# Raw five-engine kernel for a post-LN recurrent block with gated FFN: folded weights, pipelined 16-step blocks, semaphore hand-offs and double-buffered output stores

A Trainium2 kernel in raw Bass, reviewed for correctness before it was run.

## The reference

~~~python
import numpy as np
import jax
import jax.numpy as jnp
def _softmax(x, axis=-1):
    return jax.nn.softmax(x, axis=axis)
def _gelu(x):
    return jax.nn.gelu(x, approximate=True)
def _silu(x):
    return jax.nn.silu(x)
def _sigmoid(x):
    return jax.nn.sigmoid(x)
def _layernorm(x, axis=-1, eps=1e-05):
    m = jnp.mean(x, axis=axis, keepdims=True)
    v = jnp.var(x, axis=axis, keepdims=True)
    return (x - m) / jnp.sqrt(v + eps)
def _scatter_add(tgt, idx, src, axis=0):
    return tgt.at[idx].add(src)
def _segment_sum(src, seg, n):
    return jax.ops.segment_sum(src, seg, n)
kernel_name = 'mk_seq_postln_d1_jaxref_r8_d81b5e'
def setup_inputs(seed: int=0):
    np.random.seed(seed)
    _w = jnp.asarray
    def _L0_attn_setup():
        import jax, jax.numpy as jnp
        import numpy as np
        D_MODEL = 128
        D_STATE = 128
        BATCH = 8
        SEQ = 512
        key = jax.random.key(seed)
        ks = jax.random.split(key, 10)
        s = 0.1
        return {'x': jax.random.normal(ks[0], (BATCH, SEQ, D_MODEL), dtype=jnp.float32), 'Wi': jax.random.normal(ks[1], (D_STATE, D_MODEL), dtype=jnp.float32) * 0.02, 'bi': jnp.zeros((D_STATE,), dtype=jnp.float32), 'Ws': jax.random.normal(ks[2], (D_STATE, D_MODEL), dtype=jnp.float32) * 0.02, 'bs': jnp.zeros((D_STATE,), dtype=jnp.float32), 'Wo': jax.random.normal(ks[3], (D_MODEL, D_STATE), dtype=jnp.float32) * 0.02, 'bo': jnp.zeros((D_MODEL,), dtype=jnp.float32), 'A': jax.random.normal(ks[4], (D_STATE, D_STATE), dtype=jnp.float32) * s, 'B': jax.random.normal(ks[5], (D_STATE, D_STATE), dtype=jnp.float32) * s, 'C': jax.random.normal(ks[6], (D_STATE, D_STATE), dtype=jnp.float32) * s}
    _L0_attn_in = _L0_attn_setup()
    def _L0_ffn_setup():
        import jax, jax.numpy as jnp
        import numpy as np
        DIM = 128
        HIDDEN = 384
        SCALE = 1.0 / 127.0
        def _dequant(w_int, dtype):
            return w_int.astype(dtype) * jnp.asarray(SCALE, dtype)
        key = jax.random.key(seed)
        k_x, k_g, k_u, k_d = jax.random.split(key, 4)
        x = jax.random.normal(k_x, (4, 256, DIM), dtype=jnp.float32)
        w_gate = jax.random.randint(k_g, (HIDDEN, DIM), -127, 128, dtype=jnp.int32)
        w_up = jax.random.randint(k_u, (HIDDEN, DIM), -127, 128, dtype=jnp.int32)
        w_down = jax.random.randint(k_d, (DIM, HIDDEN), -127, 128, dtype=jnp.int32)
        return {'x': x, 'w_gate': w_gate, 'w_up': w_up, 'w_down': w_down}
    _L0_ffn_in = _L0_ffn_setup()
    _d = {'L0_attn_x': _L0_attn_in['x'], 'L0_attn_Wi': _L0_attn_in['Wi'], 'L0_attn_bi': _L0_attn_in['bi'], 'L0_attn_Ws': _L0_attn_in['Ws'], 'L0_attn_bs': _L0_attn_in['bs'], 'L0_attn_Wo': _L0_attn_in['Wo'], 'L0_attn_bo': _L0_attn_in['bo'], 'L0_attn_A': _L0_attn_in['A'], 'L0_attn_B': _L0_attn_in['B'], 'L0_attn_C': _L0_attn_in['C'], 'L0_ffn_w_gate': _L0_ffn_in['w_gate'], 'L0_ffn_w_up': _L0_ffn_in['w_up'], 'L0_ffn_w_down': _L0_ffn_in['w_down']}
    _x0 = _d['L0_attn_x']
    _d['L0_attn_x'] = jax.random.normal(jax.random.fold_in(jax.random.key(seed), 1), (8, 512, 128), dtype=_x0.dtype)
    del _x0
    return _d
def reference(L0_attn_x, L0_attn_Wi, L0_attn_bi, L0_attn_Ws, L0_attn_bs, L0_attn_Wo, L0_attn_bo, L0_attn_A, L0_attn_B, L0_attn_C, L0_ffn_w_gate, L0_ffn_w_up, L0_ffn_w_down):
    def _L0_attn_ref(x, Wi, bi, Ws, bs, Wo, bo, A, B, C):
        import jax, jax.numpy as jnp
        import numpy as np
        D_MODEL = 128
        D_STATE = 128
        BATCH = 8
        SEQ = 512
        u = jnp.einsum('bsd,nd->bsn', x, Wi) + bi
        sp = jnp.einsum('bsd,nd->bsn', x, Ws) + bs
        def step(state, inp):
            u_t, sp_t = inp
            state = jnp.tanh(state @ A.T + u_t @ B.T) + sp_t
            y_t = state @ C.T
            return (state, y_t)
        state0 = jnp.zeros((x.shape[0], A.shape[0]), dtype=x.dtype)
        _, ys = jax.lax.scan(step, state0, (u.transpose(1, 0, 2), sp.transpose(1, 0, 2)))
        ys = ys.transpose(1, 0, 2)
        out = jnp.einsum('bsn,dn->bsd', ys, Wo) + bo
        return out
    def _L0_ffn_ref(x, w_gate, w_up, w_down):
        import jax, jax.numpy as jnp
        import numpy as np
        DIM = 128
        HIDDEN = 384
        SCALE = 1.0 / 127.0
        def _dequant(w_int, dtype):
            return w_int.astype(dtype) * jnp.asarray(SCALE, dtype)
        wg = _dequant(w_gate, x.dtype)
        wu = _dequant(w_up, x.dtype)
        wd = _dequant(w_down, x.dtype)
        gate = jnp.einsum('bsd,hd->bsh', x, wg)
        up = jnp.einsum('bsd,hd->bsh', x, wu)
        h = jax.nn.silu(gate) * up
        return jnp.einsum('bsh,dh->bsd', h, wd)
    x = L0_attn_x
    x = _layernorm(x + _L0_attn_ref(x, L0_attn_Wi, L0_attn_bi, L0_attn_Ws, L0_attn_bs, L0_attn_Wo, L0_attn_bo, L0_attn_A, L0_attn_B, L0_attn_C), axis=-1)
    x = _layernorm(x + _L0_ffn_ref(x, L0_ffn_w_gate, L0_ffn_w_up, L0_ffn_w_down), axis=-1)
    return x
_drawn_inputs = setup_inputs
def setup_inputs(seed=0):
    import zlib
    import numpy as np
    out = dict(_drawn_inputs(seed))
    spreads = {'L0_attn_bi': (0.0, 0.1), 'L0_attn_bs': (0.0, 0.1), 'L0_attn_bo': (0.0, 0.1)}
    factors = {}
    for name, (base, spread) in spreads.items():
        noise = np.random.default_rng([zlib.crc32(name.encode()), seed]).standard_normal(out[name].shape)
        drawn = base * np.exp(spread * noise) if base else spread * noise
        out[name] = jnp.asarray(drawn.astype(out[name].dtype))
    for name, factor in factors.items():
        out[name] = (out[name] * factor).astype(out[name].dtype)
    return out
~~~

## The kernel

A first version; none has passed the check yet.

The kernel folds the state-space weights so that each time step needs one small matmul into a preloaded PSUM bank and one tanh. The mixing projection, both layer norms and the gated FFN of earlier blocks run in the gaps of that chain. The sequence is cut into 32 blocks of 16 steps by 8 batches. Every engine runs its own loop, and counting semaphores order the engines. Results leave through a two-slot `y` buffer with one store per block.

~~~python
import concourse.bass as bass
from concourse import mybir
from contextlib import ExitStack
BATCH, SEQ, D, HIDDEN = 8, 512, 128, 384
STEPS = 16
BLK = STEPS * BATCH
NBLK = SEQ // STEPS
HT = HIDDEN // D
EPS = 1e-5
SCALE = 1.0 / 127.0
RSQRT_MAGIC = 0x5F3759DF - 0x40000000 - 0x00400000
NEWTON = 3
X_CHUNKS = [(0, 256), (256, 1024), (1024, 4096)]
def post_ln_recurrent_block(nc, x_t, w_chain, w_out, bo_row, w_gate_up, w_down, out):
    fp32, int32 = mybir.dt.float32, mybir.dt.int32
    ALU = mybir.AluOpType
    TANH = mybir.ActivationFunctionType.Tanh
    ctx = ExitStack()
    with ctx:
        def sb(name, shape, dt=fp32):
            return ctx.enter_context(nc.sbuf_tensor(name, shape, dt))
        def bank(name):
            return ctx.enter_context(nc.psum_tensor(name, [128, 512], fp32))
        def sem(name):
            return ctx.enter_context(nc.semaphore(name))
        x_sb = sb("x_sb", [D, SEQ * BATCH])
        wc = sb("wc", [D, 4 * D + 2])
        A_T, B_T, Wi, Ws = (wc[:, i * D:(i + 1) * D] for i in range(4))
        bs_col, bi_col = wc[:, 4 * D:4 * D + 1], wc[:, 4 * D + 1:4 * D + 2]
        wo = sb("wo", [D, 2 * D])
        C, Wo_T = wo[:, 0:D], wo[:, D:2 * D]
        bo_sb = sb("bo_sb", [1, D])
        wgu_int = sb("wgu_int", [D, 2 * HIDDEN], int32)
        wd_int = sb("wd_int", [D, HT * D], int32)
        wgu = sb("wgu", [D, 2 * HIDDEN])
        wd = sb("wd", [D, HT * D])
        prev_x_T = sb("prev_x_T", [D, 2 * D])
        AWs_T, BWi_T = prev_x_T[:, 0:D], prev_x_T[:, D:2 * D]
        WoC_T = sb("WoC_T", [D, D])
        mix_x_T = sb("mix_x_T", [D, D])
        bias_rows = sb("bias_rows", [1, 3 * D])
        Abs_row, Bbi_row, z_bias = (bias_rows[0:1, i * D:(i + 1) * D] for i in range(3))
        out_bias = sb("out_bias", [BLK, D])
        bs_wide = sb("bs_wide", [D, BLK])
        ones = sb("ones", [128, BLK])
        ident = sb("ident", [128, 128])
        x_blk = sb("x_blk", [D, 2, BLK])
        h = sb("h", [D, 2, BLK])
        v1 = sb("v1", [BLK, D])
        x1 = sb("x1", [BLK, 2, D])
        x1_T = sb("x1_T", [D, BLK])
        th = sb("th", [D, HT, BLK])
        gt = sb("gt", [D, HT, BLK])
        hid = sb("hid", [D, HT, BLK])
        v2 = sb("v2", [BLK, D])
        y = sb("y", [BLK, 2, D])
        stats = sb("stats", [BLK, 2, 6])
        mv = sb("mv", [BLK, 2, 2])
        rs = sb("rs", [BLK, 2, 3])
        pre = [bank("pre_even"), bank("pre_odd")]
        mix_ps, x1T_ps, gate_ps, up_ps, down_ps = (
            bank(n) for n in ("mix_ps", "x1T_ps", "gate_ps", "up_ps", "down_ps"))
        setup_ps = bank("setup_ps")
        wc_loaded, wo_loaded, ffn_loaded = sem("wc_loaded"), sem("wo_loaded"), sem("ffn_loaded")
        x_loaded = [sem(f"x_loaded{i}") for i in range(len(X_CHUNKS))]
        consts_ready = sem("consts_ready")
        products = sem("products")
        folded = sem("folded")
        weights_ready = sem("weights_ready")
        x_blk_ready = sem("x_blk_ready")
        x_blk_used = sem("x_blk_used")
        z_ready = sem("z_ready")
        h_ready = sem("h_ready")
        mix_ready, mix_taken = sem("mix_ready"), sem("mix_taken")
        x1_ready = sem("x1_ready")
        x1T_ready, x1T_copied = sem("x1T_ready"), sem("x1T_copied")
        gate_ready, up_ready = sem("gate_ready"), sem("up_ready")
        th_ready = sem("th_ready")
        hid_ready = sem("hid_ready")
        down_ready, down_taken = sem("down_ready"), sem("down_taken")
        y_ready, y_stored = sem("y_ready"), sem("y_stored")
        dve_step = sem("dve_step")
        LAST = NBLK - 1
        block = ctx.enter_context(nc.Block())
        @block.sync
        def _(sp):
            sp.dma_start(wc[:], w_chain[:, :]).then_inc(wc_loaded, 16)
            for i in (1, 2):
                a, b = X_CHUNKS[i]
                sp.dma_start(x_sb[:, a:b], x_t[:, a:b]).then_inc(x_loaded[i], 16)
            def store(k, parity):
                sp.wait_ge(y_ready, k + 1)
                sp.dma_start(out[bass.ds(k * BLK, BLK), :], y[:, parity, :]).then_inc(y_stored, 16)
            with nc.sync.Fori(0, NBLK // 2) as j:
                store(j * 2, 0)
                store(j * 2 + 1, 1)
            sp.wait_ge(y_stored, 16 * NBLK)
        @block.gpsimd
        def _(pool):
            nc.gpsimd.memset(ones[:], 1.0).then_inc(consts_ready, 1)
            pool.wait_ge(consts_ready, 1)
            nc.gpsimd.affine_select(out=ident[:], in_=ones[:], compare_op=ALU.is_equal, fill=0.0,
                                    base=0, pattern=[[-1, 128]],
                                    channel_multiplier=1).then_inc(consts_ready, 1)
            def copy_x(k, parity, first=False):
                if not first:
                    pool.wait_ge(x_blk_used, k - 1)
                nc.gpsimd.tensor_copy(x_blk[:, parity, :],
                                      x_sb[:, bass.ds(k * BLK, BLK)]).then_inc(x_blk_ready, 1)
            pool.wait_ge(x_loaded[0], 16)
            copy_x(0, 0, first=True)
            copy_x(1, 1, first=True)
            pool.wait_ge(x_loaded[1], 16)
            pool.wait_ge(x_loaded[2], 16)
            with nc.gpsimd.Fori(1, NBLK // 2) as j:
                copy_x(j * 2, 0)
                copy_x(j * 2 + 1, 1)
        @block.scalar
        def _(act):
            a, b = X_CHUNKS[0]
            act.dma_start(x_sb[:, a:b], x_t[:, a:b]).then_inc(x_loaded[0], 16)
            act.dma_start(wo[:], w_out[:, :]).then_inc(wo_loaded, 16)
            act.dma_start(bo_sb[:], bo_row[:, :]).then_inc(wo_loaded, 16)
            act.dma_start(wgu_int[:], w_gate_up[:, :]).then_inc(ffn_loaded, 16)
            act.dma_start(wd_int[:], w_down[:, :]).then_inc(ffn_loaded, 16)
            def chain_tanh(k, i, parity):
                act.wait_ge(z_ready, k * STEPS + i + 1)
                nc.scalar.activation(h[:, parity, i * BATCH:(i + 1) * BATCH],
                                     pre[parity][:, i * BATCH:(i + 1) * BATCH],
                                     TANH).then_inc(h_ready, 1)
            def gate_tanh(k, j):
                act.wait_ge(gate_ready, k + 1)
                nc.scalar.activation(th[:, j, :], gate_ps[:, j * BLK:(j + 1) * BLK], TANH,
                                     scale=0.5).then_inc(th_ready, 1)
            def period(k, parity, ffn=True):
                for i in range(STEPS):
                    chain_tanh(k, i, parity)
                    if ffn and 11 <= i < 11 + HT:
                        gate_tanh(k - 1, i - 11)
            period(0, 0, ffn=False)
            period(1, 1)
            with nc.scalar.Fori(1, NBLK // 2 - 1) as j:
                period(j * 2, 0)
                period(j * 2 + 1, 1)
            period(LAST - 1, 0)
            period(LAST, 1)
            for j in range(HT):
                gate_tanh(LAST, j)
        @block.tensor
        def _(pe):
            mm = nc.tensor.matmul
            def chain_step(k, i, parity):
                at = i * BATCH
                rhs = h[:, parity, at - BATCH:at] if i else h[:, 1 - parity, BLK - BATCH:BLK]
                pe.wait_ge(h_ready, k * STEPS + i)
                mm(pre[parity][:, at:at + BATCH], A_T, rhs, start=False, stop=True,
                   skip_group_check=True).then_inc(z_ready, 1)
            def pre_x(k, parity):
                mm(pre[parity][:, 0:BLK], BWi_T, x_sb[:, bass.ds(k * BLK, BLK)],
                   start=True, stop=False, skip_group_check=True)
            def pre_prev_x(k, parity):
                mm(pre[parity][:, 0:BLK], AWs_T, x_sb[:, bass.ds(k * BLK - BATCH, BLK)],
                   start=False, stop=False, skip_group_check=True)
            def pre_bias(parity):
                mm(pre[parity][:, 0:BLK], z_bias, ones[0:1, :], start=False, stop=True,
                   skip_group_check=True)
            def mix_x(k, parity, first=False):
                if not first:
                    pe.wait_ge(mix_taken, k)
                pe.wait_ge(x_blk_ready, k + 1)
                mm(mix_ps[:, 0:D], x_blk[:, parity, :], mix_x_T[:], start=True,
                   stop=False).then_inc(x_blk_used, 1)
            def mix_h(parity):
                mm(mix_ps[:, 0:D], h[:, parity, :], WoC_T[:], start=False,
                   stop=True).then_inc(mix_ready, 1)
            def transpose_x1(k, parity):
                pe.wait_ge(x1_ready, k + 1)
                nc.tensor.transpose(x1T_ps[:, 0:BLK], x1[:, parity, :],
                                    ident[:]).then_inc(x1T_ready, 1)
            def gate(k, j):
                pe.wait_ge(x1T_copied, k + 1)
                last = mm(gate_ps[:, j * BLK:(j + 1) * BLK], wgu[:, j * D:(j + 1) * D], x1_T[:],
                          start=True, stop=True)
                if j == HT - 1:
                    last.then_inc(gate_ready, 1)
            def up(j):
                last = mm(up_ps[:, j * BLK:(j + 1) * BLK], wgu[:, HIDDEN + j * D:HIDDEN + (j + 1) * D],
                          x1_T[:], start=True, stop=True)
                if j == HT - 1:
                    last.then_inc(up_ready, 1)
            def down(k, j, first):
                if j == 0:
                    pe.wait_ge(hid_ready, k + 1)
                    if not first:
                        pe.wait_ge(down_taken, k)
                last = mm(down_ps[:, 0:D], hid[:, j, :], wd[:, j * D:(j + 1) * D],
                          start=(j == 0), stop=(j == HT - 1))
                if j == HT - 1:
                    last.then_inc(down_ready, 1)
            def period(k, parity, chain=True, mix=True, ffn_down=2, nxt=True):
                for i in range(STEPS):
                    if not (isinstance(k, int) and k == 0 and i == 0):
                        chain_step(k, i, parity)
                    if i == 0 and mix:
                        mix_h(1 - parity)
                    if 1 <= i <= HT and ffn_down:
                        down(k - 2, i - 1, ffn_down == 1)
                    if nxt and i == 4:
                        pre_x(k + 1, 1 - parity)
                    if nxt and i == 5:
                        pre_prev_x(k + 1, 1 - parity)
                    if nxt and i == 6:
                        pre_bias(1 - parity)
                    if mix and i == 7:
                        transpose_x1(k - 1, 1 - parity)
                    if mix and 8 <= i < 8 + HT:
                        gate(k - 1, i - 8)
                    if mix and 11 <= i < 11 + HT:
                        up(i - 11)
                    if i == STEPS - 1 and not (isinstance(k, int) and k == 0):
                        mix_x(k, parity)
            pe.wait_ge(wc_loaded, 16)
            mm(setup_ps[:, 0:D], Wi, B_T, start=True, stop=True)
            mm(setup_ps[:, D:2 * D], Ws, A_T, start=True, stop=True).then_inc(products, 1)
            mm(mix_ps[0:1, 0:D], bs_col, A_T, start=True, stop=True)
            mm(mix_ps[0:1, D:2 * D], bi_col, B_T, start=True, stop=True).then_inc(products, 1)
            pe.wait_ge(folded, 1)
            pe.wait_ge(x_loaded[0], 16)
            mm(pre[0][:, 0:BLK], BWi_T, x_sb[:, 0:BLK], start=True, stop=False, skip_group_check=True)
            mm(pre[0][:, BATCH:BLK], AWs_T, x_sb[:, 0:BLK - BATCH], start=False, stop=False,
               skip_group_check=True)
            pe.wait_ge(folded, 3)
            pe.wait_ge(consts_ready, 2)
            mm(pre[0][:, BATCH:BLK], Abs_row, ones[0:1, 0:BLK - BATCH], start=False, stop=False,
               skip_group_check=True)
            mm(pre[0][:, 0:BLK], Bbi_row, ones[0:1, :], start=False, stop=True,
               skip_group_check=True).then_inc(z_ready, 1)
            chain_step(0, 1, 0)
            pe.wait_ge(wo_loaded, 32)
            mm(gate_ps[:, 0:D], C, Wo_T, start=True, stop=True).then_inc(products, 1)
            chain_step(0, 2, 0)
            chain_step(0, 3, 0)
            pe.wait_ge(folded, 4)
            mm(up_ps[:, 0:D], Ws, WoC_T[:], start=True, stop=True).then_inc(products, 1)
            chain_step(0, 4, 0)
            pre_x(1, 1)
            chain_step(0, 5, 0)
            pre_prev_x(1, 1)
            chain_step(0, 6, 0)
            pre_bias(1)
            chain_step(0, 7, 0)
            pe.wait_ge(folded, 5)
            mm(down_ps[:, 0:D], bs_wide[:], WoC_T[:], start=True, stop=False)
            chain_step(0, 8, 0)
            mm(down_ps[:, 0:D], ones[0:1, :], bo_sb[:], start=False, stop=True).then_inc(products, 1)
            for i in range(9, STEPS):
                chain_step(0, i, 0)
            pe.wait_ge(folded, 7)
            mix_x(0, 0, first=True)
            pe.wait_ge(x_loaded[1], 16)
            pe.wait_ge(x_loaded[2], 16)
            pe.wait_ge(weights_ready, 2)
            period(1, 1, ffn_down=0)
            period(2, 0, ffn_down=1)
            period(3, 1)
            with nc.tensor.Fori(2, NBLK // 2 - 1) as j:
                period(j * 2, 0)
                period(j * 2 + 1, 1)
            period(LAST - 1, 0)
            period(LAST, 1, nxt=False)
            pe.wait_ge(h_ready, SEQ)
            mix_h(1)
            for j in range(HT):
                down(LAST - 1, j, False)
            transpose_x1(LAST, 1)
            for j in range(HT):
                gate(LAST, j)
            for j in range(HT):
                up(j)
            for j in range(HT):
                down(LAST, j, False)
        @block.vector
        def _(dve):
            class Counter:
                at = 0
            def steps(base):
                Counter.at = base
            def then(ins):
                Counter.at = Counter.at + 1
                ins.then_inc(dve_step, 1)
                dve.wait_ge(dve_step, Counter.at)
            def layernorm(dst, v, n, done):
                then(nc.vector.bn_stats(stats[:, n, :], v))
                then(nc.vector.bn_aggr(mv[:, n, :], stats[:, n, :]))
                mean, var = mv[:, n, 0:1], mv[:, n, 1:2]
                nh, r, t = rs[:, n, 0:1], rs[:, n, 1:2], rs[:, n, 2:3]
                then(nc.vector.tensor_scalar(nh, var, EPS, -0.5, ALU.add, ALU.mult))
                then(nc.vector.tensor_scalar(r.bitcast(int32), nh.bitcast(int32), -0.5,
                                             float(RSQRT_MAGIC), ALU.mult, ALU.add))
                for _ in range(NEWTON):
                    then(nc.vector.tensor_scalar(t, r, r, nh, ALU.mult, ALU.mult))
                    then(nc.vector.tensor_scalar(r, t, 1.5, r, ALU.add, ALU.mult))
                nc.vector.tensor_scalar(dst, v, mean, r, ALU.subtract, ALU.mult).then_inc(done, 1)
            LN_OPS = 4 + 2 * NEWTON
            PERIOD_OPS = 2 * (1 + LN_OPS) + 1
            def norm1(k, parity):
                dve.wait_ge(mix_ready, k + 1)
                nc.vector.tensor_tensor(v1[:], mix_ps[:, 0:D], out_bias[:], ALU.add).then_inc(mix_taken, 1)
                dve.wait_ge(mix_taken, k + 1)
                layernorm(x1[:, parity, :], v1[:], 0, x1_ready)
            def copy_x1T(k):
                dve.wait_ge(x1T_ready, k + 1)
                nc.vector.tensor_copy(x1_T[:], x1T_ps[:, 0:BLK]).then_inc(x1T_copied, 1)
            def hidden(k):
                dve.wait_ge(th_ready, HT * (k + 1))
                then(nc.vector.scalar_tensor_tensor(out=gt[:], in0=th[:], scalar=1.0,
                                                    in1=gate_ps[:, 0:HT * BLK].rearrange("p (j n) -> p j n", j=HT),
                                                    op0=ALU.add, op1=ALU.mult))
                dve.wait_ge(up_ready, k + 1)
                nc.vector.tensor_tensor(hid[:], gt[:], up_ps[:, 0:HT * BLK].rearrange("p (j n) -> p j n", j=HT),
                                        ALU.mult).then_inc(hid_ready, 1)
            def norm2(k, parity, reuse=True):
                dve.wait_ge(down_ready, k + 1)
                nc.vector.tensor_tensor(v2[:], down_ps[:, 0:D], x1[:, parity, :], ALU.add).then_inc(down_taken, 1)
                dve.wait_ge(down_taken, k + 1)
                if reuse:
                    dve.wait_ge(y_stored, 16 * (k - 1))
                layernorm(y[:, parity, :], v2[:], 1, y_ready)
            dve.wait_ge(products, 1)
            nc.vector.tensor_copy(prev_x_T[:, D:2 * D], setup_ps[:, 0:D])
            nc.vector.tensor_copy(prev_x_T[:, 0:D], setup_ps[:, D:2 * D]).then_inc(folded, 1)
            dve.wait_ge(products, 2)
            nc.vector.tensor_copy(bias_rows[0:1, 0:2 * D], mix_ps[0:1, 0:2 * D]).then_inc(folded, 1)
            dve.wait_ge(folded, 2)
            nc.vector.tensor_tensor(z_bias, Abs_row, Bbi_row, ALU.add).then_inc(folded, 1)
            dve.wait_ge(products, 3)
            nc.vector.tensor_copy(WoC_T[:], gate_ps[:, 0:D]).then_inc(folded, 1)
            dve.wait_ge(consts_ready, 2)
            nc.vector.tensor_scalar(bs_wide[:], ones[:], bs_col, None, ALU.mult).then_inc(folded, 1)
            dve.wait_ge(products, 4)
            nc.vector.tensor_tensor(mix_x_T[:], ident[:], up_ps[:, 0:D], ALU.add).then_inc(folded, 1)
            dve.wait_ge(products, 5)
            nc.vector.tensor_copy(out_bias[:], down_ps[:, 0:D]).then_inc(folded, 1)
            dve.wait_ge(folded, 7)
            dve.wait_ge(ffn_loaded, 32)
            nc.vector.tensor_scalar(wgu[:], wgu_int[:], SCALE, None, ALU.mult).then_inc(weights_ready, 1)
            nc.vector.tensor_scalar(wd[:], wd_int[:], SCALE, 0.5, ALU.mult, ALU.mult).then_inc(weights_ready, 1)
            steps(0)
            norm1(0, 0)
            copy_x1T(0)
            hidden(0)
            norm1(1, 1)
            copy_x1T(1)
            norm2(0, 0, reuse=False)
            hidden(1)
            norm1(2, 0)
            copy_x1T(2)
            norm2(1, 1, reuse=False)
            hidden(2)
            done = Counter.at
            per = 2 * LN_OPS + 1
            def period(k, parity):
                norm1(k - 1, 1 - parity)
                copy_x1T(k - 1)
                norm2(k - 2, parity)
                hidden(k - 1)
            with nc.vector.Fori(2, NBLK // 2) as j:
                steps((j - 2) * (2 * per) + done)
                period(j * 2, 0)
                period(j * 2 + 1, 1)
            steps(done + (NBLK - 4) * per)
            norm1(LAST, 1)
            norm2(LAST - 1, 0)
            copy_x1T(LAST)
            hidden(LAST)
            norm2(LAST, 1)
def kernel(L0_attn_x, L0_attn_Wi, L0_attn_bi, L0_attn_Ws, L0_attn_bs, L0_attn_Wo, L0_attn_bo,
           L0_attn_A, L0_attn_B, L0_attn_C, L0_ffn_w_gate, L0_ffn_w_up, L0_ffn_w_down):
    import numpy as np
    import concourse.bacc as bacc
    from concourse.bass_utils import run_bass_kernel_spmd
    cat = np.concatenate
    arrays = {
        "x_t": np.ascontiguousarray(np.transpose(L0_attn_x, (2, 1, 0))).reshape(D, SEQ * BATCH),
        "w_chain": cat([np.transpose(L0_attn_A), np.transpose(L0_attn_B), L0_attn_Wi, L0_attn_Ws,
                        np.reshape(L0_attn_bs, (D, 1)), np.reshape(L0_attn_bi, (D, 1))], axis=1),
        "w_out": cat([L0_attn_C, np.transpose(L0_attn_Wo)], axis=1),
        "bo_row": np.reshape(L0_attn_bo, (1, D)),
        "w_gate_up": cat([np.transpose(L0_ffn_w_gate), np.transpose(L0_ffn_w_up)], axis=1),
        "w_down": np.transpose(np.reshape(np.transpose(L0_ffn_w_down), (HT, D, D)), (1, 0, 2)).reshape(D, HT * D),
    }
    arrays = {n: np.ascontiguousarray(a) for n, a in arrays.items()}
    nc = bacc.Bacc("TRN2", target_bir_lowering=False, num_devices=1)
    ins = [nc.dram_tensor(n, a.shape, mybir.dt.from_np(a.dtype), kind="ExternalInput").ap()
           for n, a in arrays.items()]
    out = nc.dram_tensor("out", (SEQ * BATCH, D), mybir.dt.float32, kind="ExternalOutput").ap()
    post_ln_recurrent_block(nc, *ins, out)
    r = run_bass_kernel_spmd(nc, [arrays], core_ids=[0])
    rows = r.results[0]["out"]
    return np.ascontiguousarray(np.transpose(np.reshape(rows, (SEQ, BATCH, D)), (1, 0, 2)))
~~~

## The check

The check is the build for the chip, then a run in the instruction-level simulator with its race detector on. The run must end, and the outputs must be finite and agree with the reference within bounds. The ways it can end:

A. it passes
B. a data race: two accesses to the same memory (SBUF, PSUM or DRAM) that nothing orders, a PSUM bank conflict among them
C. a semaphore race: a wait that different increments can meet, or an increment or clear that is not ordered with a wait and can change what the wait sees
D. deadlock or hang: instructions wait on each other for ever, whether the build finds the cycle, the simulator stops, or the run times out
E. NaN or inf turns up in an output or on the way
F. wrong values: finite, but they differ from the reference by more than the check allows
G. a read of memory that was never written or still holds another tile's data, or an access out of bounds
H. the build refuses the kernel: no space, an operand or instruction that the hardware rules do not allow, or a check of the builder such as low-precision accumulation
I. the chip stops the program with an error

## The review, before the run

**Algebra and layout.** `AWs_T`, `BWi_T`, `WoC_T`, `mix_x_T` and `out_bias` each come out with the orientation their matmul needs. Block 0 skips the previous-x and `A bs` terms in its first 8 columns, which matches the zero initial state. SiLU as `(tanh(g/2)+1)*g*up` with 0.5 in `wd` is right. The negative-half bit trick yields `0x5F3759DF - bits/2`, and three Newton steps are enough. No fault found.

**Chain.** `chain_step(k,i)` waits for `h_ready >= 16k+i`; the matching tanh waits for `z_ready >= 16k+i+1`. The first `z_ready` comes from the `Bbi_row` matmul, so both totals reach 512. `pre[1-parity]` is refilled at steps 4 to 6, after the previous block's last tanh was observed. On the `pre` banks `start=True` comes only on the `BWi_T` matmul, so written bits persist for the chain adds.

**PSUM banks.** Eight tensors use eight banks.
- `mix_ps` is guarded by `mix_taken`, `down_ps` by `down_taken`.
- `gate_ps` is rewritten only after `x1T_copied`, which follows `hidden(k-1)` on Vector. Vector reads it only after all three `th_ready` increments, so it does not meet ScalarE there.
- `up_ps` is rewritten after `down` has waited on `hid_ready`.
- `x1T_ps` is rewritten after the earlier `gate` wait on `x1T_copied`.

**SBUF reuse.** `x_blk` is held by `x_blk_used >= k-1`. `h`, `x1`, `x1_T`, `th` and `hid` each have a semaphore path from last reader to next writer. `v2`, `mv` and `rs` are covered by later `dve_step` waits on an in-order engine.

**Vector counter.** The prologue makes 3·10 + 2·10 + 3 = 53 increments. Each period makes 21, and the loop runs 28 periods. `steps((j - 2) * (2 * per) + done)` and the tail base agree with that.

**Progress.** The prologue, the loops (PE periods 4–29, ScalarE 2–29, Vector 4–31) and the tails visit each block once. The final order `mix_h`, `down(30)`, transpose, gate, up, `down(31)` matches Vector's tail. No cycle found.

**Loads.** Each x chunk has its own semaphore. `wo_loaded` and `ffn_loaded` are awaited only at their full 32.

**Least trusted place: `y_stored`.** Every store does `.then_inc(y_stored, 16)` on one semaphore. SP waits only on `y_ready` between stores, never on an earlier store. Vector reuses a slot after `dve.wait_ge(y_stored, 16 * (k - 1))`.

Take `norm2(2, 0)` in the first loop trip. It waits for 16, meaning that store 0 has finished reading `y[:, 0, :]`. `norm2(1, 1)` finished earlier, so `y_ready` is already 2 and store 1 may be in flight too. Nothing orders store 1 after store 0: its only guard is `sp.wait_ge(y_ready, k + 1)`.

The same holds for every later k. `norm2(k-1)` proves only that stores up to k-3 are done, so stores k-2 and k-1 can overlap.

The Trainium skill's page "DMA: Bandwidth & Descriptors" says that a DMA's 16 counts come from engines finishing independently. It adds that DMAs from one issuing engine do not complete in FIFO order. Eight counts from store 0 and eight from store 1 therefore satisfy the wait while part of slot 0 is unread. That page warns of this shared-semaphore case and asks for one semaphore per in-flight slot.

In time, store k-2 has about two periods to finish, so output values would probably survive. A detector that reasons about order should still object to the wait. One that treats a queue as FIFO would let it through, which is the main route to a pass. The repair is one `y_stored` per parity, each awaited at its own count.

**Smaller doubts.** Float immediates on an int32 bitcast, `is_equal` in `affine_select`, and many register-valued waits could trip the builder.

A 0.33, B 0.07, C 0.46, D 0.03, E 0.01, F 0.03, G 0.01, H 0.05, I 0.01

Forecast: C

## The result

The version failed with a semaphore race.

~~~text
SemaphoreRace: DVE (I-1232) waits for semaphore $126 y_stored >= 16, which can be met by SP (I-71) (incremented it to 16) and also by SP (I-81) (incremented it to 32): on hardware the wait may pass after either.
~~~

## The repair

A later version passed the same check. Against the failing version:

~~~diff
--- before.py
+++ after.py
@@ -78,7 +78,8 @@
         th_ready = sem("th_ready")
         hid_ready = sem("hid_ready")
         down_ready, down_taken = sem("down_ready"), sem("down_taken")
-        y_ready, y_stored = sem("y_ready"), sem("y_stored")
+        y_ready = sem("y_ready")
+        y_stored = [sem("y_stored_even"), sem("y_stored_odd")]
         dve_step = sem("dve_step")
         LAST = NBLK - 1
         block = ctx.enter_context(nc.Block())
@@ -90,11 +91,12 @@
                 sp.dma_start(x_sb[:, a:b], x_t[:, a:b]).then_inc(x_loaded[i], 16)
             def store(k, parity):
                 sp.wait_ge(y_ready, k + 1)
-                sp.dma_start(out[bass.ds(k * BLK, BLK), :], y[:, parity, :]).then_inc(y_stored, 16)
+                sp.dma_start(out[bass.ds(k * BLK, BLK), :], y[:, parity, :]).then_inc(y_stored[parity], 16)
             with nc.sync.Fori(0, NBLK // 2) as j:
                 store(j * 2, 0)
                 store(j * 2 + 1, 1)
-            sp.wait_ge(y_stored, 16 * NBLK)
+            for parity in range(2):
+                sp.wait_ge(y_stored[parity], 16 * (NBLK // 2))
         @block.gpsimd
         def _(pool):
             nc.gpsimd.memset(ones[:], 1.0).then_inc(consts_ready, 1)
@@ -291,6 +293,7 @@
                 dve.wait_ge(dve_step, Counter.at)
             def layernorm(dst, v, n, done):
                 then(nc.vector.bn_stats(stats[:, n, :], v))
+                nc.vector.nop(nofuse=True)
                 then(nc.vector.bn_aggr(mv[:, n, :], stats[:, n, :]))
                 mean, var = mv[:, n, 0:1], mv[:, n, 1:2]
                 nh, r, t = rs[:, n, 0:1], rs[:, n, 1:2], rs[:, n, 2:3]
@@ -319,12 +322,12 @@
                 dve.wait_ge(up_ready, k + 1)
                 nc.vector.tensor_tensor(hid[:], gt[:], up_ps[:, 0:HT * BLK].rearrange("p (j n) -> p j n", j=HT),
                                         ALU.mult).then_inc(hid_ready, 1)
-            def norm2(k, parity, reuse=True):
+            def norm2(k, parity, stored=None):
                 dve.wait_ge(down_ready, k + 1)
                 nc.vector.tensor_tensor(v2[:], down_ps[:, 0:D], x1[:, parity, :], ALU.add).then_inc(down_taken, 1)
                 dve.wait_ge(down_taken, k + 1)
-                if reuse:
-                    dve.wait_ge(y_stored, 16 * (k - 1))
+                if stored is not None:
+                    dve.wait_ge(y_stored[parity], stored * 16)
                 layernorm(y[:, parity, :], v2[:], 1, y_ready)
             dve.wait_ge(products, 1)
             nc.vector.tensor_copy(prev_x_T[:, D:2 * D], setup_ps[:, 0:D])
@@ -351,29 +354,29 @@
             hidden(0)
             norm1(1, 1)
             copy_x1T(1)
-            norm2(0, 0, reuse=False)
+            norm2(0, 0)
             hidden(1)
             norm1(2, 0)
             copy_x1T(2)
-            norm2(1, 1, reuse=False)
+            norm2(1, 1)
             hidden(2)
             done = Counter.at
             per = 2 * LN_OPS + 1
-            def period(k, parity):
+            def period(k, parity, stored):
                 norm1(k - 1, 1 - parity)
                 copy_x1T(k - 1)
-                norm2(k - 2, parity)
+                norm2(k - 2, parity, stored)
                 hidden(k - 1)
             with nc.vector.Fori(2, NBLK // 2) as j:
                 steps((j - 2) * (2 * per) + done)
-                period(j * 2, 0)
-                period(j * 2 + 1, 1)
+                period(j * 2, 0, j - 1)
+                period(j * 2 + 1, 1, j - 1)
             steps(done + (NBLK - 4) * per)
             norm1(LAST, 1)
-            norm2(LAST - 1, 0)
+            norm2(LAST - 1, 0, NBLK // 2 - 1)
             copy_x1T(LAST)
             hidden(LAST)
-            norm2(LAST, 1)
+            norm2(LAST, 1, NBLK // 2 - 1)
 def kernel(L0_attn_x, L0_attn_Wi, L0_attn_bi, L0_attn_Ws, L0_attn_bs, L0_attn_Wo, L0_attn_bo,
            L0_attn_A, L0_attn_B, L0_attn_C, L0_ffn_w_gate, L0_ffn_w_up, L0_ffn_w_down):
     import numpy as np
~~~

## Which parts matter

Each of these was run through the same check:

- only the part of the repair at lines 354 to 358 (from `norm2(0, 0, reuse=False)`) of the failing version: was refused by the build ("ValueError: I-1085: sem-ge-imm wait on semaphore #126 (y_stored) compares with -16, which the hardware reads as unsigned 4294967280. A wait value must be between 0 and 2147483647. /   line 398, in kernel: r = run_bass_kernel_spmd(nc, [arrays], core_ids=[0])")
- only the part of the repair at lines 362 to 376 (from `def period(k, parity):`) of the failing version: was refused by the build ("ValueError: Cannot take boolean of RuntimeValue at compile time! Try & or | instead /   line 282, in post_ln_recurrent_block: @block.vector /   line 369, in _: period(j * 2, 0, j - 1)")
- the repair without its part at lines 362 to 376 (from `def period(k, parity):`) of the failing version: failed with a data race ("RaceCondition: Single-core race (core 0) / WRITE(y) without proper synchronization with prior op READ(y) that updates y_stored_even to 16, but this WRITE only waited on y_stored_even >= 0. The prior op is SDMA packets on HWDGE queue of SP (qSPDynamicHW) engines 0,1,2,3,4,5,6,7,8,9,10,11,12,13,14,15 (#3 on engine 0). / Prior Instruction I-71 :  SP DMACopy out=[dt.float32@out_set:R[SP_tmp_69][[128, 128], [1, 128]], R64[SP_bcreg1_lo:SP_bcreg1_hi]] in=[dt.float32@y_set:[[256, 128], [1, 128]], R64[SP_bcreg1_lo:SP_bcreg1_hi]] queue=qSPDynamicHW mode=Copy oob_i")

## Why

**The cause.** Both slots of `y` are stored under one semaphore. Each store ends with `.then_inc(y_stored, 16)`, and between stores SP waits only on `sp.wait_ge(y_ready, k + 1)`. Vector guards reuse of a slot with `dve.wait_ge(y_stored, 16 * (k - 1))`.

**How the message arises.** Only `k = 2` makes `16 * (k - 1)` equal 16. That is `norm2(2, 0)`, called by `period(j * 2, 0)` in Vector's first loop trip, `j = 2`.

- The wait is meant to say that store 0 has finished reading `y[:, 0, :]`.
- In Vector's program order `norm2(0, 0, reuse=False)` and `norm2(1, 1, reuse=False)` come earlier, and each raises `y_ready`.
- SP's two waits, for 1 and for 2, can therefore both be met before Vector's wait is.
- Nothing makes store 1 wait for store 0.

Only stores increment `y_stored`, 16 at a time, so the increment to 16 (I-71) is the first store and the increment to 32 (I-81) the second. Either can supply counts towards 16, which is what the message says.

By the same arithmetic each later reuse wait has stores k-2 and k-1 possibly open together. The message names one wait only, so those are not shown.

**What cures it.** There are three linked changes.

- The list `y_stored = [sem("y_stored_even"), sem("y_stored_odd")]` and `.then_inc(y_stored[parity], 16)` give each slot its own count.
- `dve.wait_ge(y_stored[parity], stored * 16)` waits on that count.
- The call sites pass the number of earlier stores of the slot. In the loop, `norm2(2j-2, 0)` must follow even stores 0, 2, …, 2j-4, which are `j - 1` stores. `norm2(2j-1, 1)` must follow odd stores up to 2j-3, again `j - 1`. In the tail the number is `NBLK // 2 - 1`, or 15.

This is a real cure. Store k+2 needs `norm2(k+2)`, which waits for store k, so only one store per semaphore is ever open.

**What the part runs show.**

- Without lines 362 to 376, `norm2` is called with `stored=None` in the loop and tail, and the wait vanishes. The run then reports a write to `y` that "only waited on y_stored_even >= 0". Splitting the semaphore is not enough; the counted wait is needed.
- Lines 362 to 376 alone put `j - 1` into the old `reuse` argument, and `if reuse:` cannot test a runtime value.
- Lines 354 to 358 alone drop `reuse=False`, so `norm2(0, 0)` waits for `16 * (0 - 1)`, or -16. Those lines only follow the new signature.

**What is not part of the cure.** The final SP wait is rewritten because the name became a list. The old one asked for the full total of all stores, so no subset could meet it. `nc.vector.nop(nofuse=True)` names no semaphore and no part of `y`, and nothing in the message concerns it. The repair without the `nop` was not run, so its purpose and whether the check needs it are not settled.

## On a chip

It could do harm: the Trainium skill's page "DMA: Bandwidth & Descriptors" says a DMA's 16 counts come from engines that finish independently, and it reports stale data on trn2 when two DMAs in flight shared a semaphore. Here Vector could overwrite `y[:, 0, :]` while part of store 0 was still unread, putting later rows into the earlier block's output. No run above measures how often that would happen, and ten Vector operations stand between the wait and the write of `y`.

## The review in hindsight

The forecast and the cause were both right. The deciding step was to ask which stores can be open when the wait is reached: "`norm2(1, 1)` finished earlier, so `y_ready` is already 2 and store 1 may be in flight too." It then checked SP's side and found `sp.wait_ge(y_ready, k + 1)` to be the only guard. The pair it named, stores 0 and 1 against a wait for 16, is the pair in the message, and the repair it proposed is the one that was made to `y_stored`.

One sentence is loose: "`norm2(k-1)` proves only that stores up to k-3 are done". That proof is itself a wait on the shared count, which the review then shows can be met by a mixture. From the second reuse wait on, the count alone does not establish even that much.

The review kept 0.33 for a pass, chiefly because the checker might treat a queue as FIFO. The result answers that: the checker did not accept two stores issued by SP as ordered.

## What to carry to other kernels

When a double-buffered slot is released by a DMA's completion count, list every DMA that may be open on that semaphore when the wait is reached. If there is more than one and nothing makes one wait for another, a count below the full total of all stores that can have been issued by then does not say which has finished, even when one engine issued them in order. Give each slot its own semaphore, and wait for 16 times the number of earlier stores of that slot, counted over prologue, loop and tail. Keep the wait when splitting the semaphore: the run that lost it traded the semaphore race for a data race.
